# A change to a kernel

A Trainium2 kernel in Tile. Each change is traced through the code before it is run; then its result is given, and at the end why.

## The inputs

From the reference program:

~~~python
kernel_name = 'mk_conv_seq_d2_conv_nchw64_1c07f4'
~~~

The reference program's inputs, by name, type and shape:

~~~text
x: float32 [8, 64, 128, 128]
L0_conv_row_in_w: float32 [256, 64]
L0_conv_row_conv_w: float32 [128, 1, 4]
L0_conv_row_conv_b: float32 [128]
L0_conv_row_xp_w: float32 [36, 128]
L0_conv_row_dt_w: float32 [128, 4]
L0_conv_row_dt_b: float32 [128]
L0_conv_row_A_log: float32 [128, 16]
L0_conv_row_D: float32 [128]
L0_conv_row_out_w: float32 [64, 128]
L0_conv_col_in_w: float32 [256, 64]
L0_conv_col_conv_w: float32 [128, 1, 4]
L0_conv_col_conv_b: float32 [128]
L0_conv_col_xp_w: float32 [36, 128]
L0_conv_col_dt_w: float32 [128, 4]
L0_conv_col_dt_b: float32 [128]
L0_conv_col_A_log: float32 [128, 16]
L0_conv_col_D: float32 [128]
L0_conv_col_out_w: float32 [64, 128]
L0_conv_gn_w: float32 [64]
L0_conv_gn_b: float32 [64]
L1_conv_origin_weight: float32 [73728]
L1_conv_P_weight: float32 [40, 73728]
L1_conv_new_param: float32 [40]
L1_conv_bn1_gamma: float32 [64]
L1_conv_bn1_beta: float32 [64]
L1_conv_bn2_gamma: float32 [64]
L1_conv_bn2_beta: float32 [64]
~~~

## The kernel

This version passes the check below.

~~~python
from contextlib import ExitStack
import numpy as np
import concourse.bass as bass
import concourse.tile as tile
from concourse import mybir
from concourse._compat import with_exitstack
F32 = mybir.dt.float32
AF = mybir.ActivationFunctionType
ALU = mybir.AluOpType
PSUM = bass.MemoryType.PSUM
DRAM = bass.MemoryType.DRAM
P = 128
C = 64
W = 128
HH = W // 2
N = 512
SEQ = N // W
NCH = W // SEQ
NS = 16
NQ = 4
NG = 4
NTAP = 4
EPS = 1e-5
LAG = 4
@with_exitstack
def tile_mamba2d_then_resblock(ctx: ExitStack, tc: tile.TileContext, x, par, gn, p_w, o_w, new_p, bn, cst, out):
    nc = tc.nc
    B = x.shape[0]
    FREE = HH * W
    NT = FREE // N
    const = ctx.enter_context(tc.tile_pool(name="const", bufs=1))
    dram = ctx.enter_context(tc.tile_pool(name="dram", bufs=1, space=DRAM))
    x1_d = dram.tile([B, P, FREE], F32, name="x1_d")
    c1_d = dram.tile([B, P, FREE], F32, name="c1_d")
    c2_d = dram.tile([B, P, FREE], F32, name="c2_d")
    w2_d = dram.tile([P, 9, P], F32, name="w2_d")
    def load(shape, src, name):
        t = const.tile(shape, F32, name=name)
        nc.sync.dma_start(out=t, in_=src)
        return t
    gmat = load([P, P], cst["gmat"], "gmat")
    gnw = load([P, 1], gn[0], "gnw")
    gnb = load([P, 1], gn[1], "gnb")
    bnp = [load([P, 1], v, f"bn{i}") for i, v in enumerate(bn)]
    w1 = const.tile([P, 9, P], F32, name="w1")
    st1 = const.tile([P, B, NT, 6], F32, name="st1")
    fold = const.tile([P, 32], F32, name="fold")
    wt = []
    with tc.tile_pool(name="prep", bufs=2) as prep, tc.tile_pool(name="prep_ps", bufs=2, space=PSUM) as prep_ps:
        ident = prep.tile([P, P], F32, name="ident", bufs=1)
        nc.sync.dma_start(out=ident, in_=cst["ident"])
        iv = ident.rearrange("p (c n) -> p n c", n=4)
        nc.vector.tensor_add(fold, iv[:, 0, :], iv[:, 1, :])
        nc.vector.tensor_add(fold, fold, iv[:, 2, :])
        nc.vector.tensor_add(fold, fold, iv[:, 3, :])
        for o, p in enumerate(par):
            inw = prep.tile([P, 2 * P], F32, name="inw")
            for hf in range(2):
                nc.sync.dma_start(out=inw[hf * C : (hf + 1) * C, :], in_=p["in_wT"])
            cw = prep.tile([P, NTAP, P], F32, name="cw")
            nc.scalar.dma_start(out=cw, in_=p["conv_wT"].partition_broadcast(P))
            wc = const.tile([P, 2, NTAP, P], F32, name=f"wc{o}")
            wz = const.tile([P, 2, P], F32, name=f"wz{o}")
            nc.vector.memset(wc, 0.0)
            nc.vector.memset(wz, 0.0)
            for hf in range(2):
                h = slice(hf * C, (hf + 1) * C)
                for j in range(NTAP):
                    nc.vector.tensor_mul(wc[h, hf, j, :], inw[h, 0:P], cw[h, j, :])
                nc.vector.tensor_copy(wz[h, hf, :], inw[h, P : 2 * P])
            xpr = prep.tile([4, P], F32, name="xpr")
            nc.sync.dma_start(out=xpr, in_=p["xp_w"][0:4, :])
            dtw = prep.tile([4, P], F32, name="dtw")
            nc.sync.dma_start(out=dtw, in_=p["dt_wT"])
            wd_ps = prep_ps.tile([P, P], F32, name="wd_ps")
            nc.tensor.matmul(wd_ps, xpr, dtw, start=True, stop=True)
            wd = const.tile([P, P], F32, name=f"wd{o}")
            nc.vector.tensor_copy(wd, wd_ps)
            xpT = const.tile([P, 4 + 2 * NS], F32, name=f"xpT{o}")
            nc.scalar.dma_start(out=xpT, in_=p["xp_wT"])
            wb = const.tile([P, NG, 32, 4], F32, name=f"wb{o}")
            for g in range(NG):
                nc.vector.tensor_copy(
                    wb[:, g], xpT[:, 4 + 4 * g : 8 + 4 * g].unsqueeze(1).to_broadcast([P, 32, 4])
                )
            A = const.tile([P, NQ, NG], F32, name=f"A{o}")
            av = p["A_log"].rearrange("(q c) (g n) -> q g c n", c=32, n=4)
            with nc.allow_non_contiguous_dma(reason="a few hundred elements, once"):
                for q in range(NQ):
                    for g in range(NG):
                        nc.scalar.dma_start(out=A[:, q, g : g + 1], in_=av[q, g].unsqueeze(2))
            nc.scalar.activation(A, A, AF.Exp)
            nc.vector.tensor_scalar(A, A, -1.0, None, ALU.mult)
            owT = prep.tile([P, C], F32, name="owT")
            nc.scalar.dma_start(out=owT, in_=p["out_wT"])
            wo = const.tile([P, 2, C], F32, name=f"wo{o}")
            for hf in range(2):
                nc.vector.tensor_scalar(wo[:, hf, :], owT, 0.25, None, ALU.mult)
            wt.append(
                dict(
                    wc=wc, wz=wz, wd=wd, wb=wb.rearrange("p g c n -> p (g c n)"), wbc=xpT[:, 4:], A=A, wo=wo,
                    conv_b=load([P, 1], p["conv_b"], f"conv_b{o}"),
                    dt_b=load([P, 1], p["dt_b"], f"dt_b{o}"),
                    D=load([P, 1], p["D"], f"D{o}"),
                )
            )
        NPAR = p_w.shape[0]
        npb = prep.tile([P, NPAR], F32, name="npb", bufs=1)
        nc.sync.dma_start(out=npb, in_=new_p.partition_broadcast(P))
        osc = prep.tile([P, 1], F32, name="osc", bufs=1)
        nc.vector.memset(osc, 1.0)
        nc.vector.tensor_copy(osc[C:P, :], npb[C:P, NPAR - 1 : NPAR])
        wacc = prep.tile([P, 9, C], F32, name="wacc", bufs=1)
        wflat = wacc.rearrange("p k c -> p (k c)")
        nc.scalar.dma_start(out=wflat, in_=o_w)
        nc.vector.tensor_scalar(wflat, wflat, osc, None, ALU.mult)
        PB = 8
        for i0 in range(0, NPAR, PB):
            pt = prep.tile([P, PB, 9 * C], F32, name="pt")
            nc.sync.dma_start(out=pt, in_=p_w[i0 : i0 + PB].rearrange("i p f -> p i f"))
            for i in range(PB):
                nc.vector.scalar_tensor_tensor(
                    wflat, pt[:, i, :], npb[:, i0 + i : i0 + i + 1], wflat, ALU.mult, ALU.add
                )
        w2s = prep.tile([P, 9, P], F32, name="w2s", bufs=1)
        for k, w in enumerate((w1, w2s)):
            nc.vector.memset(w, 0.0)
            for hf in range(2):
                nc.sync.dma_start(
                    out=w[hf * C : (hf + 1) * C, :, hf * C : (hf + 1) * C], in_=wacc[k * C : (k + 1) * C]
                )
        nc.sync.dma_start(out=w2_d, in_=w2s)
    def pooled(small, ps, mv, mat, tag):
        mean_ps, var_ps = ps
        nc.tensor.matmul(mean_ps, mat, mv[:, 0:1], start=True, stop=True)
        mean = small.tile([P, 1], F32, name=f"m_{tag}", tag="mean")
        nc.vector.tensor_copy(mean, mean_ps)
        dev = small.tile([P, 1], F32, name=f"d_{tag}", tag="dev")
        nc.vector.tensor_sub(dev, mv[:, 0:1], mean)
        v = small.tile([P, 1], F32, name=f"v_{tag}", tag="v")
        nc.vector.scalar_tensor_tensor(v, dev, dev, mv[:, 1:2], ALU.mult, ALU.add)
        nc.tensor.matmul(var_ps, mat, v, start=True, stop=True)
        ve = small.tile([P, 1], F32, name=f"ve_{tag}", tag="ve")
        nc.vector.tensor_scalar(ve, var_ps, EPS, None, ALU.add)
        sq = small.tile([P, 1], F32, name=f"sq_{tag}", tag="sq")
        nc.scalar.activation(sq, ve, AF.Sqrt)
        r = small.tile([P, 1], F32, name=f"r_{tag}", tag="r")
        nc.vector.reciprocal(r, sq)
        t = small.tile([P, 1], F32, name=f"t_{tag}", tag="t")
        nc.vector.tensor_mul(t, r, r)
        nc.vector.tensor_mul(t, t, ve)
        nc.vector.tensor_scalar(t, t, -0.5, 1.5, ALU.mult, ALU.add)
        nc.vector.tensor_mul(r, r, t)
        return mean, r
    def affine(small, mean, r, w, b, tag):
        s = small.tile([P, 1], F32, name=f"s_{tag}", tag="s")
        nc.vector.tensor_mul(s, r, w)
        t = small.tile([P, 1], F32, name=f"b_{tag}", tag="b")
        nc.vector.tensor_mul(t, mean, s)
        nc.vector.tensor_sub(t, b, t)
        return s, t
    with ExitStack() as st:
        big = st.enter_context(tc.tile_pool(name="big", bufs=1))
        rep = st.enter_context(tc.tile_pool(name="rep", bufs=2))
        unit = st.enter_context(tc.tile_pool(name="unit", bufs=8))
        work = st.enter_context(tc.tile_pool(name="work", bufs=2))
        small = st.enter_context(tc.tile_pool(name="small", bufs=2))
        scratch = st.enter_context(tc.tile_pool(name="scratch", bufs=2, space=DRAM))
        psa = st.enter_context(tc.tile_pool(name="psa", bufs=1, space=PSUM))
        psm = st.enter_context(tc.tile_pool(name="psm", bufs=1, space=PSUM))
        xt = big.tile([P, HH, W], F32, name="xt")
        xp = big.tile([P, HH, W], F32, name="xp")
        strips = []
        for k in range(2):
            strip = big.tile([P, SEQ + 2, W + 2], F32, name=f"strip{k}")
            nc.vector.memset(strip, 0.0)
            strips.append(strip)
        dAs = []
        for d in range(2):
            dA = psa.tile([P, 2, SEQ, W], F32, name=f"dA{d}")
            nc.vector.memset(dA, 0.0)
            dAs.append(dA)
        def load_image(b):
            xb = x[b].rearrange("p (h w) -> p h w", w=W)
            RB = HH // 8
            for k in range(8):
                nc.sync.dma_start(out=xt[:, k * RB : (k + 1) * RB, :], in_=xb[:, k * RB : (k + 1) * RB, :])
        def project(ps, lhsT, g, s, start, stop):
            ps = ps.rearrange("p (q t) -> p q t", t=W)
            if g["o"] == 0:
                hf, r = divmod(SEQ * g["i"], HH)
                lo, hi = max(s, 0), W + min(s, 0)
                nc.tensor.matmul(
                    ps[:, :, lo:hi], lhsT[hf], xt[:, r : r + SEQ, lo - s : hi - s], start=start, stop=stop
                )
                return
            for hf in range(2):
                lo, hi = max(hf * HH + s, 0), min((hf + 1) * HH + s, W)
                nc.tensor.matmul(
                    ps[:, :, lo:hi], lhsT[hf], g["xc"][:, :, lo - s - hf * HH : hi - s - hf * HH],
                    start=start and hf == 0, stop=stop and hf == 1, skip_group_check=True,
                )
        def prepare(g, before):
            w = wt[g["o"]]
            if g["o"] == 1:
                g["xc"] = work.tile([P, SEQ, HH], F32, name="xc", bufs=1)
                i = SEQ * g["i"]
                nc.scalar.copy(g["xc"], xt.rearrange("p h w -> p w h")[:, i : i + SEQ, :])
            yield
            cp = psm.tile([P, 2, N], F32, name="cp", tag="pt")
            for d in range(2):
                for s in range(NTAP):
                    j = NTAP - 1 - s
                    project(
                        cp[:, d, :], [w["wc"][:, 0, j, :], w["wc"][:, 1, j, :]], g,
                        s if d == 0 else -s, s == 0, s == NTAP - 1,
                    )
                    if s % 2:
                        yield
            u = work.tile([P, 2, N], F32, name="u")
            nc.scalar.activation(u, cp, AF.Silu, bias=w["conv_b"])
            if before is not None:
                nc.scalar.activation(before["sz"], before["sz"], AF.Silu)
            g["u"] = u
            yield
            dp = psm.tile([P, 2, N], F32, name="dp", tag="pt")
            for d in range(2):
                nc.tensor.matmul(dp[:, d, :], w["wd"], u[:, d, :], start=True, stop=True)
            yield
            zp = psa.tile([P, N], F32, name="zp", tag="b")
            project(zp, [w["wz"][:, 0, :], w["wz"][:, 1, :]], g, 0, True, True)
            g["sz"] = work.tile([P, N], F32, name="sz")
            nc.scalar.copy(g["sz"], zp)
            yield
            nc.scalar.activation(dp, dp, AF.Softplus, bias=w["dt_b"])
            yield
            dd = scratch.tile([2, 2, 32, NQ, N], F32, name="dd")
            def keep(k, v):
                for q in range(NQ):
                    nc.sync.dma_start(
                        out=dd[k, :, :, q, :].rearrange("d c t -> c d t"), in_=v[32 * q : 32 * (q + 1)]
                    )
            du = work.tile([P, 2, N], F32, name="du", tag="nat")
            nc.vector.tensor_mul(du, dp, u)
            keep(1, du)
            yield
            dl = work.tile([P, 2, N], F32, name="dl", tag="nat")
            nc.scalar.copy(dl, dp)
            keep(0, dl)
            yield
            bp = psm.tile([P, 2, N], F32, name="bp", tag="pt")
            for d in range(2):
                nc.tensor.matmul(bp[0 : 2 * NS, d, :], w["wbc"], u[:, d, :], start=True, stop=True)
            yield
            bc = work.tile([2 * NS, 2, N], F32, name="bc", tag="nat")
            nc.scalar.copy(bc, bp[0 : 2 * NS])
            bd = scratch.tile([2 * NS, 2, N], F32, name="bd")
            nc.sync.dma_start(out=bd, in_=bc)
            g.update(dd=dd, bd=bd)
            replicate(g, 0)
            yield
            b_tiles(g)
            yield
        def replicate(g, half):
            for d in range(2):
                for k in range(2):
                    t = rep.tile([P, 2, N], F32, name=f"rep{k}{d}")
                    src = g["dd"][k, d, :, 2 * half : 2 * half + 2, :].rearrange("c q t -> c (q t)")
                    nc.sync.dma_start(
                        out=t.rearrange("p q t -> p (q t)"), in_=src.unsqueeze(1).to_broadcast([32, 4, 2 * N])
                    )
                    g["dl du".split()[k], half, d] = t
        def c_rows(g, ng):
            t = rep.tile([P, 2, N], F32, name="c", bufs=4)
            src = g["bd"][NS + 4 * ng : NS + 4 * ng + 4].rearrange("n d t -> n (d t)")
            nc.sync.dma_start(out=t.rearrange("p d t -> p (d t)"), in_=src.partition_broadcast(32))
            return t
        def b_tiles(g):
            for ng in (0, 2):
                t = rep.tile([P, N], F32, name=f"b{ng}", bufs=1)
                src = g["bd"][4 * ng : 4 * ng + 4, 1, :]
                nc.sync.dma_start(out=t, in_=src.partition_broadcast(32))
                for half in range(2):
                    g["pb", 2 * NG * half + 2 * ng + 1] = t
        def where(r):
            half, k = divmod(r, 2 * NG)
            return half, k // 2, k % 2
        def by_pool(r):
            return r % 4 == 1
        def b_rows(g, r):
            half, ng, d = where(r)
            if by_pool(r):
                return
            pb = psa.tile([P, N], F32, name="pb", tag="b")
            nc.tensor.matmul(pb, wt[g["o"]]["wb"][:, P * ng : P * (ng + 1)], g["u"][:, d, :], start=True, stop=True)
            g["pb", r] = pb
        def decay(g, r):
            half, ng, d = where(r)
            dA = dAs[d]
            t = slice(1, W) if d == 0 else slice(0, W - 1)
            dl = g["dl", half, d].rearrange("p q (s t) -> p q s t", t=W)
            for j in range(2):
                nc.scalar.activation(
                    dA[:, j, :, t], dl[:, j, :, t], AF.Exp, scale=wt[g["o"]]["A"][:, 2 * half + j, ng : ng + 1]
                )
        def drive(g, r, engine):
            half, ng, d = where(r)
            s = unit.tile([P, 2, N], F32, name="s")
            pb = g.pop(("pb", r))
            engine.tensor_mul(s, g["du", half, d], pb.unsqueeze(1).to_broadcast([P, 2, N]))
            g["s", r] = s
        def scan(g, r):
            half, ng, d = where(r)
            a = dAs[d].rearrange("p j s t -> p (j s t)")
            s = g["s", r].rearrange("p j t -> p (j t)")
            if d == 0:
                nc.vector.tensor_tensor_scan(s, a, s, 0.0, ALU.mult, ALU.add)
            else:
                nc.vector.tensor_tensor_scan(s[:, ::-1], a[:, ::-1], s[:, ::-1], 0.0, ALU.mult, ALU.add)
        def weigh(g, r):
            s, c = g["s", r], g.pop(("c", r))
            nc.gpsimd.tensor_mul(s, s, c.unsqueeze(1).to_broadcast([P, 2, N]))
        def add_up(g, r):
            half, ng, d = where(r)
            if r == 0:
                g["yp"] = psa.tile([P, N], F32, name="yp")
            s = g.pop(("s", r))
            for j in range(2):
                q = 2 * half + j
                nc.tensor.matmul(
                    g["yp"][32 * q : 32 * (q + 1), :], fold, s[:, j, :], start=(ng == 0 and d == 0),
                    stop=(ng == NG - 1 and d == 1), skip_group_check=True,
                )
        def skip(g):
            g["y"] = work.tile([P, N], F32, name="y", tag="tok", bufs=3)
            nc.gpsimd.tensor_add(g["y"], g["u"][:, 0, :], g["u"][:, 1, :])
        def gate(g):
            y = g["y"]
            nc.vector.scalar_tensor_tensor(y, y, wt[g["o"]]["D"], g["yp"], ALU.mult, ALU.add)
            nc.gpsimd.tensor_mul(y, y, g["sz"])
        def emit(g):
            o, i, w = g["o"], g["i"], wt[g["o"]]
            op = psm.tile([P, 2, N], F32, name="op", tag="pt")[:, 0, :]
            nc.tensor.matmul(op, w["wo"].rearrange("p h c -> p (h c)"), g["y"], start=True, stop=True)
            yield
            o3 = op.rearrange("p (q t) -> p q t", t=W)
            if o == 0:
                hf, r = divmod(SEQ * i, HH)
                hs = slice(hf * C, (hf + 1) * C)
                nc.scalar.copy(xp[hs, r : r + SEQ, :], o3[hs])
            else:
                for hf in range(2):
                    hs = slice(hf * C, (hf + 1) * C)
                    v = xp[hs, :, SEQ * i : SEQ * (i + 1)].rearrange("p h w -> p w h")
                    nc.vector.tensor_add(v, o3[hs, :, hf * HH : (hf + 1) * HH], v)
                if i == 0:
                    stats[g["b"]] = small.tile([P, NCH, 6], F32, name="gst", bufs=1)
                nc.vector.bn_stats(stats[g["b"]][:, i, :], xp[:, :, SEQ * i : SEQ * (i + 1)])
            yield
        def normalize(b, stt):
            xf = xp.rearrange("p h w -> p (h w)")
            mv = small.tile([P, 2], F32, name="gmv")
            nc.vector.bn_aggr(mv, stt)
            ps = psm.tile([P, 2, N], F32, name="gps", tag="pt")
            mean, r = pooled(small, [ps[:, j, 0:1] for j in range(2)], mv, gmat, "gn")
            s, t = affine(small, mean, r, gnw, gnb, "gn")
            yield
            V = 2 * N
            for k in range(FREE // V):
                v = xf[:, V * k : V * (k + 1)]
                nc.scalar.activation(v, v, AF.Silu, bias=t, scale=s)
                if k % 2 == 0:
                    continue
                for j in range(4 * (k // 2), 4 * (k // 2) + 4):
                    xr = work.tile([P, N], F32, name="xr", tag="tok", bufs=3)
                    c = slice(N * j, N * (j + 1))
                    nc.sync.dma_start(out=xr, in_=x[b][:, c])
                    nc.gpsimd.tensor_add(xr, xr, xf[:, c])
                    nc.sync.dma_start(out=x1_d[b][:, c], in_=xr)
                    if j % 2:
                        yield
        def strip_of(b, t):
            x1 = x1_d[b].rearrange("p (h w) -> p h w", w=W)
            strip = strips[t % 2]
            lo, hi = max(SEQ * t - 1, 0), min(SEQ * (t + 1) + 1, HH)
            nc.sync.dma_start(out=strip[:, lo - SEQ * t + 1 : hi - SEQ * t + 1, 1 : W + 1], in_=x1[:, lo:hi, :])
            if t == 0:
                nc.vector.memset(strip[0:C, 0, :], 0.0)
                nc.sync.dma_start(out=strip[C:P, 0, 1 : W + 1], in_=x1[0:C, HH - 1, :])
            if t == NT - 1:
                nc.vector.memset(strip[C:P, SEQ + 1, :], 0.0)
                nc.sync.dma_start(out=strip[0:C, SEQ + 1, 1 : W + 1], in_=x1[C:P, 0, :])
        def conv1(b):
            for t in range(NT):
                if t == 0:
                    strip_of(b, 0)
                    yield
                if t + 1 < NT:
                    strip_of(b, t + 1)
                ps = psm.tile([P, 2, N], F32, name="cps", tag="pt")[:, 0, :]
                for k in range(9):
                    kh, kw = divmod(k, 3)
                    nc.tensor.matmul(
                        ps.rearrange("p (r w) -> p r w", w=W), w1[:, k, :],
                        strips[t % 2][:, kh : kh + SEQ, kw : kw + W], start=(k == 0), stop=(k == 8),
                    )
                    if k % 3 == 2:
                        yield
                nc.vector.bn_stats(st1[:, b, t, :], ps)
                cs = work.tile([P, N], F32, name="cs", tag="tok", bufs=3)
                nc.scalar.copy(cs, ps)
                nc.sync.dma_start(out=c1_d[b][:, t * N : (t + 1) * N], in_=cs)
                yield
        UN = 4 * NG
        PER = 2 * NCH
        PREP = (0, 1, 2, 3, 4, 5, 6, 7, 8, 9, 10, 11, 12, 13)
        OUT = 13
        CONV = (14, 15, 0, 1)
        gs = [dict(b=b, o=o, i=i) for b in range(B) for o in range(2) for i in range(NCH)]
        total = UN * len(gs)
        stats = {}
        pieces, norm, conv3, output = (iter(()) for _ in range(4))
        def at(s):
            return gs[s // UN], s % UN
        def fetch(s):
            if s < total and s % 2 == 0:
                g, r = at(s)
                t = c_rows(g, where(r)[1])
                for d in range(2):
                    g["c", r + d] = t[:, d, :]
        with tc.manual_schedule():
            load_image(0)
            for _ in prepare(gs[0], None):
                pass
            fetch(0)
            fetch(2)
            decay(*at(0))
            b_rows(*at(0))
            drive(*at(0), nc.vector)
            drive(*at(1), nc.gpsimd)
            for s in range(total + UN):
                n, r = divmod(s, UN)
                live = n < len(gs)
                prev = gs[n - 1] if n else None
                if r == 0:
                    for _ in pieces:
                        pass
                    pieces = prepare(gs[n + 1], gs[n]) if n + 1 < len(gs) else iter(())
                if r == 1 and live:
                    replicate(gs[n], 1)
                if s + 1 < total:
                    decay(*at(s + 1))
                    if not by_pool((s + 1) % UN):
                        drive(*at(s + 1), nc.vector)
                if s + 3 < total and by_pool((s + 3) % UN):
                    drive(*at(s + 3), nc.gpsimd)
                if live:
                    scan(*at(s))
                    weigh(*at(s))
                if r == LAG - 2 and prev:
                    skip(prev)
                if r == LAG and prev:
                    gate(prev)
                if s == total - 1:
                    nc.scalar.activation(gs[n]["sz"], gs[n]["sz"], AF.Silu)
                if s + 2 < total:
                    b_rows(*at(s + 2))
                if LAG <= s < total + LAG:
                    add_up(*at(s - LAG))
                if r in CONV and n % PER > 1 or r >= CONV[0] and n % PER == 1:
                    if r == CONV[0]:
                        next(output, None)
                    next(conv3, None)
                if r in PREP:
                    next(pieces, None)
                fetch(s + 4)
                if r == OUT and prev:
                    if n % PER == 1:
                        for _ in norm:
                            pass
                        next(conv3, None)
                    output = emit(prev)
                    next(output)
                elif r == OUT + 1:
                    next(output, None)
                    if n % PER == 0 and prev:
                        for _ in conv3:
                            pass
                        norm = normalize(prev["b"], stats.pop(prev["b"]))
                        conv3 = conv1(prev["b"])
                elif r == 8 and live and n % PER == PER - 2 and gs[n]["b"] + 1 < B:
                    load_image(gs[n]["b"] + 1)
                if n % PER == 0 and r > OUT + 1 or n % PER == 1 and r < OUT:
                    next(norm, None)
            for _ in norm:
                pass
            for _ in conv3:
                pass
    with ExitStack() as st:
        big = st.enter_context(tc.tile_pool(name="big2", bufs=1))
        stage = st.enter_context(tc.tile_pool(name="stage", bufs=3))
        small = st.enter_context(tc.tile_pool(name="small2", bufs=1))
        psm = st.enter_context(tc.tile_pool(name="psm2", bufs=1, space=PSUM))
        psw = st.enter_context(tc.tile_pool(name="psw2", bufs=3, space=PSUM))
        w2 = big.tile([P, 9, P], F32, name="w2")
        nc.sync.dma_start(out=w2, in_=w2_d)
        bmat = small.tile([P, P], F32, name="bmat")
        nc.sync.dma_start(out=bmat, in_=cst["bmat"])
        mv = small.tile([P, 2], F32, name="mv1")
        nc.vector.bn_aggr(mv, st1.rearrange("p b t s -> p (b t s)"))
        pps = psm.tile([P, 4], F32, name="pps")
        mean, r = pooled(small, [pps[:, 0:1], pps[:, 1:2]], mv, bmat, "bn1")
        s, t = affine(small, mean, r, bnp[0], bnp[1], "bn1")
        def halo(xp):
            nc.sync.dma_start(out=xp[0:C, HH + 1, 1 : W + 1], in_=xp[C:P, 1, 1 : W + 1])
            nc.scalar.dma_start(out=xp[C:P, 0, 1 : W + 1], in_=xp[0:C, HH, 1 : W + 1])
        def conv3x3(xp, w, stats, dst):
            for t in range(0, NT, 2):
                ps = psw.tile([P, 2, N], F32, name="cps")
                for j in range(2):
                    for k in range(9):
                        kh, kw = divmod(k, 3)
                        r = SEQ * (t + j) + kh
                        nc.tensor.matmul(
                            ps[:, j, :].rearrange("p (r w) -> p r w", w=W), w[:, k, :],
                            xp[:, r : r + SEQ, kw : kw + W], start=(k == 0), stop=(k == 8),
                        )
                    nc.vector.bn_stats(stats[:, t + j, :], ps[:, j, :])
                cs = stage.tile([P, 2 * N], F32, name="cs")
                nc.scalar.copy(cs, ps.rearrange("p j n -> p (j n)"))
                nc.sync.dma_start(out=dst[:, t * N : (t + 2) * N], in_=cs)
        xps = []
        for k in range(2):
            xp = big.tile([P, HH + 2, W + 2], F32, name=f"xp{k}")
            nc.vector.memset(xp, 0.0)
            xps.append(xp)
        st2 = small.tile([P, B, NT, 6], F32, name="st2")
        RB = HH // 4
        for b in range(B):
            xp = xps[b % 2]
            cb = c1_d[b].rearrange("p (h w) -> p h w", w=W)
            for k in range(4):
                ct = stage.tile([P, RB, W], F32, name="ct")
                nc.scalar.dma_start(out=ct, in_=cb[:, k * RB : (k + 1) * RB, :])
                nc.scalar.activation(
                    xp[:, 1 + k * RB : 1 + (k + 1) * RB, 1 : W + 1], ct, AF.Relu, bias=t, scale=s
                )
            halo(xp)
            conv3x3(xp, w2, st2[:, b], c2_d[b])
        mv2 = small.tile([P, 2], F32, name="mv2")
        nc.vector.bn_aggr(mv2, st2.rearrange("p b t s -> p (b t s)"))
        mean, r = pooled(small, [pps[:, 2:3], pps[:, 3:4]], mv2, bmat, "bn2")
        s, t = affine(small, mean, r, bnp[2], bnp[3], "bn2")
        CH = 2048
        for b in range(B):
            for k in range(0, FREE, CH):
                cc = stage.tile([P, CH], F32, name="cc")
                nc.sync.dma_start(out=cc, in_=c2_d[b, :, k : k + CH])
                xx = stage.tile([P, CH], F32, name="xx")
                nc.scalar.dma_start(out=xx, in_=x1_d[b, :, k : k + CH])
                nc.vector.scalar_tensor_tensor(cc, cc, s, xx, ALU.mult, ALU.add)
                nc.scalar.activation(cc, cc, AF.Relu, bias=t)
                nc.gpsimd.dma_start(out=out[b, :, k : k + CH], in_=cc)
def _constants():
    p = np.arange(P)
    sel = np.zeros((4, 2 * NS, 2 * NS), np.float32)
    sel[[0, 2, 3]] = np.eye(2 * NS)
    c = p % C
    gmat = np.where(c[:, None] // 16 == c[None, :] // 16, 1.0 / 32, 0.0).astype(np.float32)
    bmat = np.where(c[:, None] == c[None, :], 0.5, 0.0).astype(np.float32)
    return {"sel": sel.reshape(P, 2 * NS), "ident": np.eye(P, dtype=np.float32), "gmat": gmat, "bmat": bmat}
def kernel(**inputs):
    import concourse.bacc as bacc
    from concourse.bass_utils import run_bass_kernel_spmd as run
    inputs = {k: np.asarray(v) for k, v in inputs.items()}
    nc = bacc.Bacc("TRN2", target_bir_lowering=False, num_devices=1)
    arrays = {}
    def give(name, a):
        a = np.ascontiguousarray(a)
        arrays[name] = a
        return nc.dram_tensor(name, a.shape, mybir.dt.from_np(a.dtype), kind="ExternalInput").ap()
    def twice(v):
        return np.concatenate([v, v]).reshape(P, 1)
    x = inputs["x"]
    B = x.shape[0]
    xh = give("x_h", x.reshape(B, C, 2, HH, W).transpose(0, 2, 1, 3, 4).reshape(B, P, HH * W))
    par = []
    for o in ("row", "col"):
        g = {k: inputs[f"L0_conv_{o}_{k}"] for k in ("in_w", "conv_w", "conv_b", "xp_w", "dt_w", "dt_b", "A_log", "D", "out_w")}
        laid = {
            "in_wT": g["in_w"].T,
            "conv_wT": g["conv_w"][:, 0, :].T,
            "conv_b": g["conv_b"].reshape(P, 1),
            "xp_w": g["xp_w"],
            "xp_wT": g["xp_w"].T,
            "dt_wT": g["dt_w"].T,
            "dt_b": g["dt_b"].reshape(P, 1),
            "A_log": g["A_log"],
            "D": g["D"].reshape(P, 1),
            "out_wT": g["out_w"].T,
        }
        par.append({k: give(f"{o}_{k}", v) for k, v in laid.items()})
    gn = [give(f"gn_{k}", twice(inputs[f"L0_conv_gn_{k}"])) for k in ("w", "b")]
    pw = inputs["L1_conv_P_weight"]
    p_w = give("p_w", pw.reshape(-1, 2, C, C, 9).transpose(0, 1, 3, 4, 2).reshape(-1, P, 9 * C))
    o_w = give("o_w", inputs["L1_conv_origin_weight"].reshape(2, C, C, 9).transpose(0, 2, 3, 1).reshape(P, 9 * C))
    new_p = give("new_p", inputs["L1_conv_new_param"])
    bn = [give(f"{k}", twice(inputs[f"L1_conv_{k}"])) for k in ("bn1_gamma", "bn1_beta", "bn2_gamma", "bn2_beta")]
    cst = {k: give(f"cst_{k}", v) for k, v in _constants().items()}
    out = nc.dram_tensor("out_0", (B, P, HH * W), F32, kind="ExternalOutput").ap()
    with tile.TileContext(nc) as tc:
        tile_mamba2d_then_resblock(tc, xh, par, gn, p_w, o_w, new_p, bn, cst, out)
    r = run(nc, [arrays], core_ids=[0])
    got = r.results[0]["out_0"]
    return np.ascontiguousarray(got.reshape(B, 2, C, HH, W).transpose(0, 2, 1, 3, 4).reshape(B, C, W, W))
~~~

## The check

Each version is built for the chip and then run in the instruction-level simulator with its race detector on. The run must end, and the outputs must be finite and agree with the reference within bounds. A version can fail by a data race, a semaphore race, a deadlock, NaN or inf, wrong values, a read of memory that it has not written, or a refusal by the build. The simulator fills memory that was never written with NaN and refuses most reads of bytes that still belong to an earlier tile. Tile gives a tile its slot at its first write; tiles of one tag take their slots in the order in which the code first writes them, while other ready work may be reordered; a deadlock over slots is found when the kernel is built.

## Change 1, to the kernel above

~~~diff
--- before.py
+++ after.py
@@ -223,18 +223,23 @@
                 nc.scalar.activation(before["sz"], before["sz"], AF.Silu)
             g["u"] = u
             yield
+            bp = psm.tile([P, 2, N], F32, name="bp", tag="pt")
+            for d in range(2):
+                nc.tensor.matmul(bp[0 : 2 * NS, d, :], w["wbc"], u[:, d, :], start=True, stop=True)
+            yield
+            bc = work.tile([2 * NS, 2, N], F32, name="bc", tag="nat")
+            nc.scalar.copy(bc, bp[0 : 2 * NS])
+            bd = scratch.tile([2 * NS, 2, N], F32, name="bd")
+            nc.sync.dma_start(out=bd, in_=bc)
+            g["bd"] = bd
             dp = psm.tile([P, 2, N], F32, name="dp", tag="pt")
             for d in range(2):
                 nc.tensor.matmul(dp[:, d, :], w["wd"], u[:, d, :], start=True, stop=True)
             yield
-            zp = psa.tile([P, N], F32, name="zp", tag="b")
-            project(zp, [w["wz"][:, 0, :], w["wz"][:, 1, :]], g, 0, True, True)
-            g["sz"] = work.tile([P, N], F32, name="sz")
-            nc.scalar.copy(g["sz"], zp)
-            yield
             nc.scalar.activation(dp, dp, AF.Softplus, bias=w["dt_b"])
-            yield
-            dd = scratch.tile([2, 2, 32, NQ, N], F32, name="dd")
+            b_tile(g, 0)
+            yield
+            dd = g["dd"] = scratch.tile([2, 2, 32, NQ, N], F32, name="dd")
             def keep(k, v):
                 for q in range(NQ):
                     nc.sync.dma_start(
@@ -248,18 +253,13 @@
             nc.scalar.copy(dl, dp)
             keep(0, dl)
             yield
-            bp = psm.tile([P, 2, N], F32, name="bp", tag="pt")
-            for d in range(2):
-                nc.tensor.matmul(bp[0 : 2 * NS, d, :], w["wbc"], u[:, d, :], start=True, stop=True)
-            yield
-            bc = work.tile([2 * NS, 2, N], F32, name="bc", tag="nat")
-            nc.scalar.copy(bc, bp[0 : 2 * NS])
-            bd = scratch.tile([2 * NS, 2, N], F32, name="bd")
-            nc.sync.dma_start(out=bd, in_=bc)
-            g.update(dd=dd, bd=bd)
+            zp = psa.tile([P, N], F32, name="zp", tag="b")
+            project(zp, [w["wz"][:, 0, :], w["wz"][:, 1, :]], g, 0, True, True)
+            g["sz"] = work.tile([P, N], F32, name="sz")
+            nc.scalar.copy(g["sz"], zp)
+            yield
             replicate(g, 0)
-            yield
-            b_tiles(g)
+            b_tile(g, 2)
             yield
         def replicate(g, half):
             for d in range(2):
@@ -275,13 +275,11 @@
             src = g["bd"][NS + 4 * ng : NS + 4 * ng + 4].rearrange("n d t -> n (d t)")
             nc.sync.dma_start(out=t.rearrange("p d t -> p (d t)"), in_=src.partition_broadcast(32))
             return t
-        def b_tiles(g):
-            for ng in (0, 2):
-                t = rep.tile([P, N], F32, name=f"b{ng}", bufs=1)
-                src = g["bd"][4 * ng : 4 * ng + 4, 1, :]
-                nc.sync.dma_start(out=t, in_=src.partition_broadcast(32))
-                for half in range(2):
-                    g["pb", 2 * NG * half + 2 * ng + 1] = t
+        def b_tile(g, ng):
+            t = rep.tile([P, N], F32, name=f"b{ng}", bufs=1)
+            nc.sync.dma_start(out=t, in_=g["bd"][4 * ng : 4 * ng + 4, 1, :].partition_broadcast(32))
+            for half in range(2):
+                g["pb", 2 * NG * half + 2 * ng + 1] = t
         def where(r):
             half, k = divmod(r, 2 * NG)
             return half, k // 2, k % 2
@@ -365,20 +363,15 @@
             mean, r = pooled(small, [ps[:, j, 0:1] for j in range(2)], mv, gmat, "gn")
             s, t = affine(small, mean, r, gnw, gnb, "gn")
             yield
-            V = 2 * N
-            for k in range(FREE // V):
-                v = xf[:, V * k : V * (k + 1)]
-                nc.scalar.activation(v, v, AF.Silu, bias=t, scale=s)
-                if k % 2 == 0:
-                    continue
-                for j in range(4 * (k // 2), 4 * (k // 2) + 4):
-                    xr = work.tile([P, N], F32, name="xr", tag="tok", bufs=3)
-                    c = slice(N * j, N * (j + 1))
-                    nc.sync.dma_start(out=xr, in_=x[b][:, c])
-                    nc.gpsimd.tensor_add(xr, xr, xf[:, c])
-                    nc.sync.dma_start(out=x1_d[b][:, c], in_=xr)
-                    if j % 2:
-                        yield
+            for k in range(NT):
+                c = slice(N * k, N * (k + 1))
+                nc.scalar.activation(xf[:, c], xf[:, c], AF.Silu, bias=t, scale=s)
+                xr = work.tile([P, N], F32, name="xr", tag="tok", bufs=3)
+                nc.sync.dma_start(out=xr, in_=x[b][:, c])
+                yield
+                nc.gpsimd.tensor_add(xr, xr, xf[:, c])
+                nc.sync.dma_start(out=x1_d[b][:, c], in_=xr)
+                yield
         def strip_of(b, t):
             x1 = x1_d[b].rearrange("p (h w) -> p h w", w=W)
             strip = strips[t % 2]
@@ -391,12 +384,11 @@
                 nc.vector.memset(strip[C:P, SEQ + 1, :], 0.0)
                 nc.sync.dma_start(out=strip[0:C, SEQ + 1, 1 : W + 1], in_=x1[C:P, 0, :])
         def conv1(b):
-            for t in range(NT):
-                if t == 0:
-                    strip_of(b, 0)
-                    yield
-                if t + 1 < NT:
-                    strip_of(b, t + 1)
+            strip_of(b, 1)
+            yield
+            for t in [*range(1, NT), 0]:
+                if t:
+                    strip_of(b, (t + 1) % NT)
                 ps = psm.tile([P, 2, N], F32, name="cps", tag="pt")[:, 0, :]
                 for k in range(9):
                     kh, kw = divmod(k, 3)
@@ -413,8 +405,9 @@
                 yield
         UN = 4 * NG
         PER = 2 * NCH
-        PREP = (0, 1, 2, 3, 4, 5, 6, 7, 8, 9, 10, 11, 12, 13)
+        PREP = (0, 1, 2, 3, 4, 5, 6, 7, 8, 9, 10, 11, 12)
         OUT = 13
+        NORM = (5, 7)
         CONV = (14, 15, 0, 1)
         gs = [dict(b=b, o=o, i=i) for b in range(B) for o in range(2) for i in range(NCH)]
         total = UN * len(gs)
@@ -457,8 +450,8 @@
                 if live:
                     scan(*at(s))
                     weigh(*at(s))
-                if r == LAG - 2 and prev:
-                    skip(prev)
+                if r == UN - 2 and live:
+                    skip(gs[n])
                 if r == LAG and prev:
                     gate(prev)
                 if s == total - 1:
@@ -467,17 +460,17 @@
                     b_rows(*at(s + 2))
                 if LAG <= s < total + LAG:
                     add_up(*at(s - LAG))
-                if r in CONV and n % PER > 1 or r >= CONV[0] and n % PER == 1:
+                if r in CONV and n % PER > 4 or r >= CONV[0] and n % PER == 4:
                     if r == CONV[0]:
                         next(output, None)
                     next(conv3, None)
                 if r in PREP:
                     next(pieces, None)
+                if r in NORM and n % PER:
+                    next(norm, None)
                 fetch(s + 4)
                 if r == OUT and prev:
-                    if n % PER == 1:
-                        for _ in norm:
-                            pass
+                    if n % PER == 4:
                         next(conv3, None)
                     output = emit(prev)
                     next(output)
@@ -487,11 +480,10 @@
                         for _ in conv3:
                             pass
                         norm = normalize(prev["b"], stats.pop(prev["b"]))
+                        next(norm)
                         conv3 = conv1(prev["b"])
                 elif r == 8 and live and n % PER == PER - 2 and gs[n]["b"] + 1 < B:
                     load_image(gs[n]["b"] + 1)
-                if n % PER == 0 and r > OUT + 1 or n % PER == 1 and r < OUT:
-                    next(norm, None)
             for _ in norm:
                 pass
             for _ in conv3:
~~~

### Trace

1. The hunks, in order.
- H1, `prepare`: the `bp`/`bc`/`bd` block moves before `dp`; `zp` leaves; `b_tile(g, 0)` follows the Softplus. Tags `pt` (psm, 1 slot), `nat` (2 slots), `b0` (1 slot).
- H2: `zp`/`sz` now come after `dl`; `replicate(g, 0)` and `b_tile(g, 2)` share the last piece. Tags `b` (psa, 1 slot), `sz`, `rep*`, `b2`.
- H3: `b_tiles` becomes `b_tile(g, ng)`.
- H4, `normalize`: 16 chunks of N = 512, two yields each. Touches `xp`, `x1_d`, tag `tok` (3 slots).
- H5, `conv1`: tile order 1..15, 0; strips, `x1_d`.
- H6: `PREP` loses 13; `NORM = (5, 7)`.
- H7: `skip` moves to r = 14 of the live group.
- H8: conv3 starts at n % PER == 4; norm advances at r = 5, 7 when n % PER is non-zero.
- H9: `next(norm)` at creation; the old stepping is gone, and so, in H8, is the drain at n % PER == 1.

2. Pieces of `prepare`. The yields: 1 after `xc`, 4 in the conv taps (s = 1, 3 for each d), then u, bp, bc+dp, Softplus+`b_tile(0)`, du, dl, zp, replicate+`b_tile(2)`. That is 13 pieces for r = 0..12, matching `PREP`. So u is at r = 5, bp 6, bc and dp 7, `b0` 8, du 9, dl 10, zp 11, replicate and `b2` 12.

3. Does `b0` (bufs=1) get its new write before the old tile's last read is issued? Its keys are 8·half + 2·ng + 1, so 1 and 9. Unit 9 is driven by `drive(*at(s + 3), nc.gpsimd)` at r = 6, before r = 8. `b2` has keys 5 and 13; unit 13 is driven at r = 10, before r = 12. The next group first reads `b0` at r = 14 and `b2` at its r = 2. Both slots are free in time.

4. `bd` is written at r = 7 and first read by `b_tile(g, 0)` at r = 8. `fetch(s + 4)` reaches the next group at r = 12. The write precedes every read.

5. Tag `b`, one slot. At r = 10 `b_rows` writes pb for unit 12; at r = 11 `drive(at(s + 1))` reads it, and `b_rows` for unit 13 returns early since 13 % 4 == 1. `zp` is written after that and copied at once to `sz`. At r = 12 pb for unit 14 follows. The chain has no reader issued after its successor's write.

6. `replicate(g, 0)` at r = 12, two slots per `rep{k}{d}`. The live tiles are half 0 of group n (last used by unit 7, decay at r = 6) and half 1 (written r = 1). The half 0 slot is taken again. First use by the next group: `drive` of unit 1 at r = 14, `decay` of unit 0 at r = 15. Both follow r = 12. `sz` of group n+1 is written at r = 11; `sz` of n−1 was last read by `gate` at r = 4, so one of two slots is free.

7. Tag `pt`: cp r = 1..5, bp r = 6..7, dp r = 7..10. conv3 steps at r = 14, 15, 0, 1 give three matmul triples and the copy, and `next(conv3)` at r = 1 is issued before the cp piece. `op` is written at r = 13 and read at r = 14 by `next(output)` ahead of the conv step. At n % PER == 4 the extra step at r = 13 consumes the `strip_of(b, 1)` piece, so alignment is kept. The 16 tiles take groups 4..20.

8. Tag `tok`, three slots. With m = n % PER in 5..16: `cs` at r = 1 (DMA issued at once), `gate` r = 4, `xr` r = 5 to 7, `emit` reads y(n−1) at r = 13, y(n) written at r = 14. At r = 5 only y(n−1) is held for long, so `xr` finds a slot; at r = 14 y(n−1) has its last reader issued. No cycle over slots forms.

9. Does conv1 read `x1_d` after norm writes it? norm is created at m = 0, r = 14, and `next(norm)` runs the statistics piece. Group m ≥ 1 runs chunk k = m − 1: Silu at r = 5, add and store at r = 7. Chunk k covers rows 4k..4k+3 of both halves. `strip_of(b, 1)` at m = 4, r = 13 reads rows 3..8, chunks 0..2, stored by m = 3. `strip_of(b, 2)` at m = 4, r = 14 reads rows 7..12, chunk 3, stored at m = 4, r = 7. Tile t is begun at m = t + 3 and loads strip t+1, needing chunk t+2, stored at m = t + 3, r = 7. Strip 15 at m = 17 needs rows 59..63 and row 0; strip 0 at m = 18 needs row 63, chunk 15, stored at m = 16. Every read follows its store. Strip 0 goes to `strips[0]` while t = 15 uses `strips[1]`, and all six rows of each strip are rewritten or zeroed on load.

10. Does the next image overwrite `xp` before norm reads it? `xp` is one tile of shape [128, 64, 128]. For o = 0, `emit` does `nc.scalar.copy(xp[hs, r : r + SEQ, :], o3[hs])` with `hf, r = divmod(4·i, 64)`. The group emitted in iteration m is prev, with i = m − 1; its copy is the second piece, at r = 14. The removed drain `for _ in norm` at m = 1 used to guard this.
- m = 1: chunk 0 (rows 0..3) is read at r = 5 and r = 7; i = 0 writes rows 0..3 of partitions 0..63 at r = 14.
- m = 8: chunk 7 (rows 28..31), then i = 7 writes rows 28..31.
- m = 16: chunk 15 (rows 60..63), then i = 15 writes rows 60..63.
- m = 17: i = 16 gives hf = 1, r = 0, after all chunks.
Each write comes after the add in program order, and Tile's WAR tracking on `xp` orders them. The in-place Silu never touches new data, since chunk k is done before row block k is rewritten. The suspicion closes with a margin of seven steps.

11. End of the run. The last iteration n = len(gs) has m = 0: `emit` of the last group, the old conv3 drained, norm created, then `for _ in norm` and `for _ in conv3` in that order; the step at r = 15 needs m >= 4 and does not fire. For the first image norm is empty until m = 0 recurs.

12. `skip(gs[n])` at r = 14 reads u of the live group, held until the next-but-one u is written at r = 5. `gate` at r = 4 of the next iteration finds y. The last group is live at r = 14 and gets its y. Engines and operands are unchanged in kind: GpSimd touches SBUF only, shapes are [128, 512]. No pool grows.

13. Weighing. Piece counts match, every one-slot tag has its readers issued before the next write, and `x1_d` is stored before each strip load. The riskiest new access is the copy of the next image into `xp` while norm is still spread over 16 groups; it is closed by `NORM = (5, 7)` with `n % PER` non-zero, which finishes chunk m − 1 before `emit` writes block m − 1 at r = 14. The forecast is a pass.

Verdict before the run: it passes the check (chance of passing: 88 in 100).

### Result

The version passed the check. It also gave the right result on a Trainium2 chip.

## Why change 1 passed

A near version produced NaN or inf:

~~~text
NonfiniteError: x1_d_60 has 16384 nan elements, 16.666666666666664%
~~~

From that version to this one:

~~~diff
--- before.py
+++ after.py
@@ -461,5 +461,5 @@
                 if LAG <= s < total + LAG:
                     add_up(*at(s - LAG))
-                if r in CONV and n % PER > 3 or r >= CONV[0] and n % PER == 3:
+                if r in CONV and n % PER > 4 or r >= CONV[0] and n % PER == 4:
                     if r == CONV[0]:
                         next(output, None)
@@ -471,5 +471,5 @@
                 fetch(s + 4)
                 if r == OUT and prev:
-                    if n % PER == 3:
+                    if n % PER == 4:
                         next(conv3, None)
                     output = emit(prev)
~~~

The deciding place is `conv1` reading `x1_d` while `normalize` is still filling it. With m = n % PER, `NORM = (5, 7)` stores chunk k (rows 4k..4k+3) at m = k + 1, r = 7. For t = 1..13, tile t first calls `strip_of(b, (t + 1) % NT)`, which reads rows 4t+3..4t+8 and so reaches into chunk t + 2, stored at m = t + 3. With `n % PER == 4`, tile t begins at m = t + 3, r = 14, seven steps after that store.

The near version has 3 in both hunks. Its `strip_of(b, 1)` at m = 3, r = 13 reads rows 3..8 and is still safe. At r = 14, `strip_of(b, 2)` reads rows 7..12, but row 12 belongs to chunk 3, stored at m = 4. The load spans 128 × 6 × 128 = 98304 elements, and one row is 128 × 128 = 16384, one sixth. That matches "16384 nan elements, 16.666666666666664%", and this load is the first in program order to reach a row not yet stored; the message names only `x1_d_60`.

The rule comes from the code: with the waits left to Tile, as here, a row's store must stand before its load in program order, because Tile by itself adds no wait on a store traced after the load. On a chip the near version would load stale DRAM bytes (not run).

The trace in hindsight. Step 9 decided it: tile t begins at m = t + 3 and needs chunk t + 2, stored at r = 7 of the same group, which is the margin the near version loses.



Step 13 ranked the copy into `xp` as the riskiest access. That margin is also seven steps (r = 7 to r = 14), but the near version failed at the `x1_d` load. No step rested on left-out lines. Step 10 relied on Tile ordering the write to `xp` after the add. The pass settles that order and the slot questions of steps 3, 5, 7 and 8, and the chip run gave the right values.

To carry over. When a producer that fills a DRAM tile is spread over loop steps and its consumer starts before it ends, tabulate for each load the last row it touches, halo row included, against the step that stores that row.
